# A change to a kernel

A Trainium2 kernel in Tile for eight cores. Each change is traced through the code before it is run; then its result is given, and at the end why.

## The inputs

From the reference program:

~~~python
kernel_name = 'mk_macaron_d2_jaxref_r8_bb349e'
~~~

The reference program's inputs, by name, type and shape, before any split over the cores:

~~~text
L0_attn_x: bfloat16 [16, 256, 128]
L0_attn_W_theta: bfloat16 [32, 128]
L0_attn_W_phi: bfloat16 [32, 128]
L0_attn_W_g: bfloat16 [128, 128]
L0_ffn_w1_w: bfloat16 [512, 128]
L0_ffn_w1_s: bfloat16 [512]
L0_ffn_w2_w: bfloat16 [512, 128]
L0_ffn_w2_s: bfloat16 [512]
L0_ffn_h1_w: bfloat16 [512, 512]
L0_ffn_h1_s: bfloat16 [512]
L0_ffn_h2_w: bfloat16 [512, 512]
L0_ffn_h2_s: bfloat16 [512]
L0_ffn_w3_w: bfloat16 [128, 512]
L0_ffn_w3_s: bfloat16 [128]
L1_attn_W_Q: bfloat16 [128, 128]
L1_attn_W_K: bfloat16 [128, 128]
L1_attn_W_V: bfloat16 [128, 128]
L1_attn_W_O: bfloat16 [128, 128]
L1_ffn_Wr: bfloat16 [8, 128]
L1_ffn_A: bfloat16 [8, 64, 128]
L1_ffn_Bw: bfloat16 [8, 128, 64]
~~~

## The kernel

This version passes the check below.

~~~python
import numpy as np
import ml_dtypes
from concourse import mybir
BF = mybir.dt.bfloat16
F32 = mybir.dt.float32
I32 = mybir.dt.int32
ACT = mybir.ActivationFunctionType
OP = mybir.AluOpType
AX = mybir.AxisListType
_SHARD = ("core_a", "core_b", "hbm")
SCALE = float(1.0 / np.sqrt(8.0))
SAFE = float(75.0 * np.sqrt(8.0))
def input_shard_spec():
    return {"L0_attn_x": (_SHARD, None, None)}
def _consts():
    p = np.arange(128)
    ident = np.eye(128)
    rot = np.zeros((128, 128))
    rot[p[1::2], p[0::2]] = -1.0
    rot[p[0::2], p[1::2]] = 1.0
    mneg = np.where(p[None, :] > p[:, None], -1e30, 0.0)
    head = (p[:, None] // 8 == np.arange(16)[None, :]).astype(np.float32)
    sel = np.repeat(p[:, None, None] % 32 == np.arange(4)[None, :, None], 128, axis=2).reshape(128, 512)
    b = np.concatenate([ident, rot, np.zeros((128, 128)), mneg, sel, head], axis=1).astype(ml_dtypes.bfloat16)
    onehot = 0.25 * (p[:, None] // 16 == np.arange(8)[None, :])
    half = (p[:, None] // 8 % 4 == np.arange(4)[None, :])
    k = (p % 8) // 2
    inv = 10000.0 ** (-2.0 * k / 8.0)
    ang = np.arange(256)[None, :] * inv[:, None]
    f = np.concatenate([onehot, half, np.cos(ang), np.sin(ang)], axis=1).astype(np.float32)
    return b, f
TICK = 3.4
LOW, HIGH = 3100, 4600
class View:
    def __init__(self, buf, steps=()):
        self.buf, self.steps = buf, steps
    def __getitem__(self, key):
        return View(self.buf, self.steps + (("[]", key, {}),))
    def rearrange(self, *a, **k):
        return View(self.buf, self.steps + (("rearrange", a, k),))
    def to_broadcast(self, *a, **k):
        return View(self.buf, self.steps + (("to_broadcast", a, k),))
    def real(self):
        ap = self.buf.place()
        for name, a, k in self.steps:
            ap = ap[a] if name == "[]" else getattr(ap, name)(*a, **k)
        return ap
    def box(self):
        key = next((a for name, a, _ in self.steps[:1] if name == "[]"), slice(None))
        key = key if isinstance(key, tuple) else (key,)
        out = []
        for i, n in enumerate(self.buf.shape):
            k = key[i] if i < len(key) else slice(None)
            out.append((k, k + 1) if isinstance(k, int) else (k.start or 0, n if k.stop is None else k.stop))
        return out
class Buf:
    def __init__(self, shape, dt, ap=None, banks=None, ready=0.0):
        self.shape, self.dt, self.ap, self.banks, self.ready = shape, dt, ap, banks, ready
        self.psum = ap is None or banks is not None
        self.lazy = ap is None
        self.bank, self.history, self.users = None, [], []
    def place(self):
        if not self.lazy:
            return self.ap
        b = self.banks[self.bank or 0]
        return b[:] if self.dt == F32 else b[:].bitcast(self.dt)
    def __getitem__(self, key):
        return View(self)[key]
class Op:
    def __init__(self, alts, deps, chain, lag):
        self.alts, self.deps, self.chain, self.lag = alts, deps, chain, lag
        self.succ, self.bufs, self.ready = [], set(), 0.0
class Scheduler:
    def __init__(self, nc):
        self.engines = {"PE": nc.tensor, "ACT": nc.scalar, "DVE": nc.vector, "POOL": nc.gpsimd}
        self.ops, self.chain, self.last = [], 0, None
    def __call__(self, key):
        return Recorder(self, key)
    def cost(self, key, m, views, kw):
        out, ins = views[0], [v for v in views[1:]]
        size = lambda v: int(np.prod(v.real().shape[1:]))
        n = max(size(v) for v in views)
        if key == "PE":
            return 0.028 if any(v.real().shape[0] == 32 for v in ins) else max(size(out), 122) * 0.00046
        if key == "ACT":
            return 0.055 + n * 0.00083 + (0.09 if any(isinstance(kw.get(k), View) for k in ("bias", "scale")) else 0.0)
        if key == "POOL":
            if "memset" in m:
                return 0.14
            if "dma" in m:
                return 0.5
            if OP.pow in kw["args"]:
                return 0.664
            return 0.58 if "affine" in m else 0.36 + n * 0.00124
        wide = any(v.buf.dt == F32 for v in views if size(v) > 16) or sum(size(v) > 16 for v in ins) > 1 or "bn" in m
        by = 0.06 if "scalar" in m and any(size(v) == 1 for v in ins) else 0.0
        if by and not wide and not any(v.buf.psum for v in views):
            return 0.125 + n * 0.00027
        if kw.get("strided"):
            return 0.335
        return 0.065 + by * (n > 16) + n * (0.00105 if wide else 0.00052 if any(v.buf.psum for v in views) else 0.00038)
    def columns(self, reads, writes):
        return int(np.prod(writes[0].real().shape[1:])) * reads[0].real().shape[0] / 128
    def call(self, key, m, a, k):
        out = a[0] if a else k["out"]
        views = [v for v in list(a) + list(k.values()) if isinstance(v, View)]
        writes = [out] + [k[n] for n in ("accum_out",) if n in k]
        reads = [v for v in views if not any(v is w for w in writes)]
        real = lambda v: v.real() if isinstance(v, View) else v
        fn = lambda: getattr(self.engines[key], m)(*[real(v) for v in a], **{n: real(v) for n, v in k.items()})
        info = {**k, "args": a, "strided": any("t p" in str(st) for st in out.steps)}
        return (key,), fn, reads, writes, self.cost(key, m, [out] + reads, info)
    def add(self, alts, reads, writes, lag=0.0):
        deps = {}
        bufs = set()
        for views, w in ((reads, False), (writes, True)):
            for v in views:
                bufs.add(v.buf)
                box = v.box()
                for op, b2, w2 in v.buf.history:
                    if v.buf.psum or ((w or w2) and all(a < d and c < b for (a, b), (c, d) in zip(box, b2))):
                        deps[op] = max(deps.get(op, 0), 1 if (w2 and not w) else 0)
        cols = self.columns(reads, writes) if alts[0][0] == ("PE",) else 0
        last = self.last
        keys = alts[0][0]
        if (last and len(alts) == 1 and keys == ("PE",) and last.alts[0][0] == ("PE",) and last.chain == self.chain
                and writes[0].buf.psum and writes[0].buf is last.out and set(deps) <= set(last.deps) | {last}
                and all(b.ready <= last.ready for b in bufs)):
            op = last
            fn0, c0 = op.alts[0][1], op.alts[0][2]
            fn1 = alts[0][1]
            op.alts = [(keys, lambda: (fn0(), fn1()), c0 + alts[0][2])]
            op.columns += cols
            op.n += 1
        else:
            op = Op(alts, deps, self.chain, lag)
            op.n = 1
            op.columns = cols
            self.ops.append(op)
        for b in bufs:
            op.bufs.add(b)
            op.ready = max(op.ready, b.ready)
            if op not in b.users:
                b.users.append(op)
        op.out = (writes or reads)[0].buf
        for views, w in ((reads, False), (writes, True)):
            for v in views:
                v.buf.history.append((op, v.box(), w))
        self.last = op
    def either(self, *calls):
        got = [self.call(*c) for c in calls]
        self.add([(g[0], g[1], g[4]) for g in got], got[0][2], got[0][3])
    def latency(self, p, pk, q, qk, raw):
        if pk == qk:
            return 0.0 if pk == ("PE",) or not raw else 0.12
        return 0.08 if pk == ("POOL",) else 0.2 if pk == ("PE",) else 0.16
    def tails(self):
        for op in self.ops:
            op.succ = []
        for op in self.ops:
            for d, raw in op.deps.items():
                if d is not op:
                    d.succ.append((op, raw))
        tail = {}
        for op in reversed(self.ops):
            c = min(a[2] for a in op.alts)
            tail[op] = c + op.lag + max((tail[q] + self.latency(op, op.alts[0][0], q, q.alts[0][0], r) for q, r in op.succ), default=0.0)
        return tail
    def run(self, prio, start, window):
        free = dict(start)
        left = {op: sum(d is not op for d in op.deps) for op in self.ops}
        users = {}
        banks = [(0.0, None, ())] * self.nbanks
        where, fin, order, cands = {}, {}, [], {}
        columns, used = [], {}
        def enter(op):
            cands[op] = [max([op.ready] + [fin[d][0] + self.latency(d, fin[d][1], op, a[0], raw) for d, raw in op.deps.items() if d is not op])
                         for a in op.alts]
        for op in self.ops:
            if not left[op]:
                enter(op)
        total = 0.0
        while cands:
            opts = []
            idle = [i for i, (_, b, _) in enumerate(banks) if b is None or users.get(b, 0) == len(b.users)]
            for op, ready in cands.items():
                new = [b for b in op.bufs if b.lazy and b not in where]
                t0 = 0.0
                if new:
                    if not idle:
                        continue
                    t0 = min(banks[i][0] for i in idle)
                best = None
                for a, r in zip(op.alts, ready):
                    t = max([r, t0] + [free[k] for k in a[0]])
                    if best is None or t + a[2] < best[0]:
                        best = (t + a[2], t, a)
                opts.append((best[1], best[2], op, best[0], new))
            if not opts:
                return None
            first = min(opts, key=lambda o: o[0])
            same = [o for o in opts if set(o[1][0]) & set(first[1][0]) and o[0] <= first[0] + window]
            t, a, op, end, new = max(same, key=lambda o: prio[o[2]])
            fill = None
            if "PE" in a[0]:
                gap = t - free["PE"] - 0.1
                columns = [c for c in columns if c[0] > t - TICK]
                have = sum(c[1] for c in columns)
                spare = [i for i in idle if banks[i][0] <= free["PE"] + 0.05]
                spare += [r for r in self.parked if used.get(r, 0.0) <= free["PE"] + 0.05 and r not in op.bufs]
                if spare and have < HIGH:
                    k = min(max(int(gap / 0.12), 0), -(-(HIGH - have) // 256))
                    forced = min(max(-(-(LOW - have) // 256) - k, 0), 3) if t > 7 else 0
                    if k + forced > 0:
                        fill = (spare[0], int(k + forced))
                        late = max(free["PE"] + (k + forced) * 0.12 - t, 0.0)
                        t, end = t + late, end + late
                        columns.append((t, 256 * (k + forced)))
                columns.append((end, op.columns))
            for b in new:
                i = min(idle, key=lambda i: banks[i][0])
                banks[i] = (0.0, b, ())
                where[b] = i
            for b in op.bufs:
                if b.lazy:
                    users[b] = users.get(b, 0) + 1
                    banks[where[b]] = (max(banks[where[b]][0], end + 0.2), b, ())
            for b in op.bufs:
                used[b] = end + 0.2
            for k in a[0]:
                free[k] = end
            fin[op] = (end + op.lag, a[0])
            total = max(total, end + op.lag)
            order.append((op, a, t, fill))
            del cands[op]
            for q, _ in op.succ:
                left[q] -= 1
                if not left[q]:
                    enter(q)
        return total, order, where
    def emit(self, result):
        total, order, where = result
        for b, i in where.items():
            b.bank = i
        for op, a, _, fill in order:
            for _ in range(fill[1] if fill else 0):
                self.filler(fill[0])
            a[1]()
class Recorder:
    def __init__(self, sched, key):
        self.sched, self.key = sched, key
    def __getattr__(self, m):
        def record(*a, **k):
            c = self.sched.call(self.key, m, a, k)
            self.sched.add([(c[0], c[1], c[4])], c[2], c[3], lag=2.2 if "dma" in m else 0.0)
        return record
def kernel(tc, ins, outs):
    nc = tc.nc
    out = outs[0]
    cb_np, cf_np = _consts()
    cb_d = nc.inline_tensor(cb_np, name="cbf")
    cf_d = nc.inline_tensor(cf_np, name="cff")
    with tc.sbuf_pool(name="wp", bufs=1) as wp, tc.psum_pool(name="pp", bufs=1) as pp:
        S = Scheduler(nc)
        T, A, V, G = S("PE"), S("ACT"), S("DVE"), S("POOL")
        resid = [Buf((128, 512), F32, ap=pp.tile([128, 512], F32, name=f"resid{b}")[:]) for b in range(2)]
        for r in resid:
            r.psum = True
        banks = [pp.tile([128, 512], F32, name=f"bank{i}") for i in range(6)]
        S.nbanks = len(banks)
        count = [0]
        def psum(dt=F32):
            return Buf((128, 512 if dt == F32 else 1024), dt, banks=banks)
        def sb(shape, dt, name, ready=0.0):
            count[0] += 1
            return Buf(tuple(shape), dt, ap=wp.tile(list(shape), dt, name=f"{name}_{count[0]}")[:], ready=ready)
        x_sb = sb([128, 4, 128], BF, "x_sb", 2.4)
        idt = sb([128, 128], BF, "idt", 1.7)
        cb = sb([128, 1040], BF, "cb", 9.0)
        cf = sb([128, 524], F32, "cf", 11.8)
        scs = [sb([128, 4 if i < 4 else 1], BF, "sc", r) for i, r in enumerate((2.8, 3.5, 4.1, 6.1, 7.7))]
        w1n = sb([128, 4, 128], BF, "w1n", 3.3)
        w2n = sb([128, 4, 128], BF, "w2n", 4.1)
        h1n = sb([128, 4, 512], BF, "h1n", 6.0)
        h2n = sb([128, 4, 512], BF, "h2n", 7.6)
        w3n = sb([128, 512], BF, "w3n", 8.1)
        wth = sb([128, 128], BF, "wth", 6.0)
        wph = sb([128, 128], BF, "wph", 6.0)
        wgn = sb([128, 128], BF, "wgn", 6.0)
        wqn = sb([128, 4, 128], BF, "wqn", 10.8)
        ann = sb([128, 4, 128], BF, "ann", 9.3)
        bwn = sb([128, 8, 64], BF, "bwn", 10.0)
        wrn = sb([128, 128], BF, "wrn", 6.0)
        nmT = [sb([128, 256], BF, "nmT") for b in range(2)]
        vag = [sb([128, 2, 16, 9], BF, "vag") for b in range(2)]
        neghalf = sb([128, 2], F32, "neghalf", 0.3)
        warm = sb([128, 1], BF, "warm")
        table = Buf((1,), F32, ap=warm.ap)
        ident = idt[:]
        rot, head = cb[:, 128:256], cb[:, 1024:1040]
        mneg = cb[:, 256:512]
        sel = lambda r, j: cb[r, 512 + 128 * j:640 + 128 * j]
        onehot, m4 = cf[:, 0:8], cf[:, 8:12]
        cossin = cf[:, 12:524]
        rows4 = lambda a: a[:, :].rearrange("(p t) i -> p t i", t=4)
        scol = lambda n: ins[f"L0_ffn_{n}_s"][:].rearrange("(p t) -> p t", t=4)
        nc.sync.dma_start(out=x_sb.ap.rearrange("p (b t) f -> p b t f", b=2),
                          in_=ins["L0_attn_x"][:, :, :].rearrange("b (p t) f -> p b t f", p=128))
        for i, n in enumerate(("w1", "w2")):
            nc.scalar.dma_start(out=scs[i].ap, in_=scol(n))
        nc.sync.dma_start(out=w1n.ap, in_=rows4(ins["L0_ffn_w1_w"]))
        nc.sync.dma_start(out=w2n.ap, in_=rows4(ins["L0_ffn_w2_w"]))
        nc.sync.dma_start(out=scs[2].ap, in_=scol("h1"))
        nc.sync.dma_start(out=h1n.ap, in_=rows4(ins["L0_ffn_h1_w"]))
        nc.sync.dma_start(out=scs[3].ap, in_=scol("h2"))
        nc.sync.dma_start(out=h2n.ap, in_=rows4(ins["L0_ffn_h2_w"]))
        nc.sync.dma_start(out=scs[4].ap, in_=ins["L0_ffn_w3_s"][:].rearrange("(t p) -> p t", p=128))
        nc.sync.dma_start(out=w3n.ap, in_=ins["L0_ffn_w3_w"][:, :])
        nc.sync.dma_start(out=cb.ap, in_=cb_d[:, :])
        nc.sync.dma_start(out=ann.ap, in_=ins["L1_ffn_A"][:, :, :].rearrange("e r h -> (e r) h").rearrange("(p t) h -> p t h", t=4))
        nc.sync.dma_start(out=bwn.ap, in_=ins["L1_ffn_Bw"][:, :, :].rearrange("e h r -> h e r"))
        for i, n in enumerate("QKVO"):
            nc.sync.dma_start(out=wqn.ap[:, i, :], in_=ins[f"L1_attn_W_{n}"][:, :])
        nc.sync.dma_start(out=cf.ap, in_=cf_d[:, :])
        one = wp.tile([128, 128], BF, name="one")
        nc.gpsimd.memset(one[:], 1.0)
        nc.gpsimd.affine_select(out=idt.ap, in_=one[:], pattern=[[1, 128]], compare_op=OP.is_equal,
                                fill=0.0, base=0, channel_multiplier=-1)
        nc.vector.memset(neghalf.ap, -0.5)
        nc.scalar.activation(warm.ap, neghalf.ap[:, 0:1], ACT.Gelu)
        def tok(b, t):
            return resid[b][:, 128 * t:128 * t + 128]
        def accum(b, t, lhsT, rhs):
            T.matmul(tok(b, t), lhsT=lhsT, rhs=rhs, start=False, stop=False, skip_group_check=True)
        def copy(dst, src):
            S.either(("DVE", "tensor_copy", (dst, src), {}), ("ACT", "copy", (dst, src), {}))
        def scaled(dst, src, by):
            S.either(("DVE", "tensor_scalar", (dst, src, by, None, OP.mult), {}),
                     ("ACT", "activation", (dst, src, ACT.Copy), {"scale": by}))
        def act(dst, src, func, **k):
            c = S.call("ACT", "activation", (dst, src, func), k)
            S.add([(c[0], c[1], c[4])], c[2] + [table[:]], c[3])
        def layernorm(b, src=None, natural=False):
            st = sb([128, 2, 6], F32, "st")
            mv = sb([128, 2, 2], F32, "mv")
            rs = sb([128, 2], F32, "rs")
            ve = sb([128, 2], F32, "ve")
            xc = sb([128, 2, 128], BF, "xc")
            xt = sb([128, 2, 128], BF, "xt")
            xn = sb([128, 256], BF, "xn")
            if src is None:
                src = [tok(b, t) for t in range(2)]
            for t in range(2):
                V.bn_stats(st[:, t, :], src[t])
            for t in range(2):
                V.bn_aggr(mv[:, t, :], st[:, t, :])
            V.tensor_scalar(ve[:], mv[:, :, 1], 1e-5, None, OP.add)
            G.tensor_tensor(rs[:], ve[:], neghalf[:], OP.pow)
            for t in range(2):
                S.either(("ACT", "activation", (xc[:, t, :], src[t], ACT.Identity), {"bias": mv[:, t, 0:1], "scale": -1.0}),
                         ("DVE", "tensor_scalar", (xc[:, t, :], src[t], mv[:, t, 0:1], -1.0, OP.subtract, OP.mult), {}))
            for t in range(2):
                scaled(xt[:, t, :], xc[:, t, :], rs[:, t:t + 1])
            ps = psum(BF)
            for t in range(2):
                T.transpose(ps[:, 128 * t:128 * t + 128], xt[:, t, :], ident)
            if natural:
                dst, ps = xn[:].rearrange("f (p t) -> f t p", t=2), ps[:, 0:256].rearrange("f (t p) -> f t p", t=2)
            else:
                dst, ps = xn[:], ps[:, 0:256]
            S.either(("DVE", "tensor_scalar", (dst, ps, -1.0, None, OP.mult), {}), ("ACT", "mul", (dst, ps, -1.0), {}))
            return xn
        dg = [sb([128, 4 if i < 4 else 1, 128], BF, "dg") for i in range(5)]
        wT = sb([128, 8, 128], BF, "wT")
        h1T = sb([128, 4, 512], BF, "h1T")
        h2T = sb([128, 4, 512], BF, "h2T")
        w3T = sb([128, 4, 128], BF, "w3T")
        wgT = sb([128, 256], BF, "wgT")
        wtT = sb([128, 128], BF, "wtT")
        bwT = sb([128, 4, 128], BF, "bwT")
        woT = sb([128, 2, 128], BF, "woT")
        wrT = sb([128, 8], BF, "wrT")
        wqT = sb([128, 4, 128], BF, "wqT")
        flat = lambda a: a.rearrange("p a b -> p (a b)")
        def diag(i):
            n = 4 if i < 4 else 1
            a = (dg[i][:, :, :], ident.rearrange("p (o f) -> p o f", o=1).to_broadcast([128, n, 128]),
                 scs[i][:, :].rearrange("p (n o) -> p n o", o=1).to_broadcast([128, n, 128]), OP.mult)
            S.either(("DVE", "tensor_tensor", a, {}), ("POOL", "tensor_tensor", a, {}))
        def scaled_T(blocks, diags, dst, half=False):
            ps = psum()
            for i, (blk_, d) in enumerate(zip(blocks, diags)):
                T.matmul(ps[:, 128 * i:128 * i + 128], lhsT=blk_, rhs=d, start=True, stop=True)
            src = ps[:, 0:128 * len(blocks)]
            if half:
                S.either(("DVE", "tensor_scalar", (dst, src, 0.5, None, OP.mult), {}), ("ACT", "mul", (dst, src, 0.5), {}))
            else:
                copy(dst, src)
        def prep_w(nat, i, half):
            diag(i)
            scaled_T([nat[:, t, :] for t in range(4)], [dg[i][:, t, :] for t in range(4)], flat(wT[:, 4 * i:4 * i + 4, :]), half)
        def prep_h(nat, i, dst):
            diag(i)
            for k in range(4):
                scaled_T([nat[:, t, k::4] for t in range(4)], [dg[i][:, t, :] for t in range(4)], dst[:, k, :])
        def prep_w3():
            diag(4)
            scaled_T([w3n[:, t::4] for t in range(4)], [dg[4][:, 0, :]] * 4, flat(w3T[:]), True)
        def late_loads():
            for t in (wth, wph, wrn):
                G.memset(t[:], 0.0)
            G.dma_start(out=wgn[:], in_=ins["L0_attn_W_g"][:, :])
            G.dma_start(out=wph[0:32, :], in_=ins["L0_attn_W_phi"][:, :])
            G.dma_start(out=wth[0:32, :], in_=ins["L0_attn_W_theta"][:, :])
            G.dma_start(out=wrn[0:8, :], in_=ins["L1_ffn_Wr"][:, :])
            for b in range(2):
                G.memset(nmT[b][:], 0.0)
                G.memset(vag[b][:, :, :, 8:9], 1.0)
        def prep_a1():
            ps = psum(BF)
            for t, w in enumerate((wph, wgn, wth)):
                T.transpose(ps[:, 128 * t:128 * t + 128], w[:], ident)
            copy(wgT[:], ps[:, 0:256])
            copy(wtT[:], ps[:, 256:384])
        def prep_l1():
            ps = psum(BF)
            bf = bwn[:].rearrange("p e r -> p (e r)")
            for t in range(4):
                T.transpose(ps[:, 128 * t:128 * t + 128], bf[:, t::4], ident)
            copy(flat(bwT[:]), ps[:, 0:512])
            ps = psum(BF)
            for t, w in enumerate((wqn[:, 2, :], wqn[:, 3, :], wrn[:])):
                T.transpose(ps[:, 128 * t:128 + 128 * t], w, ident)
            copy(flat(woT[:]), ps[:, 0:256])
            copy(wrT[:], ps[:, 256:264])
            pq = psum()
            for i in range(2):
                T.matmul(pq[:, 256 * i:256 * i + 128], lhsT=wqn[:, i, :], rhs=ident, start=True, stop=True)
                T.matmul(pq[:, 256 * i + 128:256 * i + 256], lhsT=wqn[:, i, :], rhs=rot, start=True, stop=True)
            copy(flat(wqT[:]), pq[:])
        def ffn(xn, b):
            g = sb([128, 4, 256], BF, "g")
            for hf in range(2):
                pa, pb = psum(), psum()
                th = sb([128, 512], F32, "th")
                for i in range(2):
                    T.matmul(pa[:, 256 * i:256 * i + 256], lhsT=wT[:, 2 * hf + i, :], rhs=xn[:], start=True, stop=True)
                act(th[:], pa[:], ACT.Tanh, scale=0.5)
                for i in range(2):
                    T.matmul(pb[:, 256 * i:256 * i + 256], lhsT=wT[:, 4 + 2 * hf + i, :], rhs=xn[:], start=True, stop=True)
                V.scalar_tensor_tensor(th[:], th[:], 1.0, pa[:], OP.add, OP.mult)
                V.tensor_tensor(flat(g[:, 2 * hf:2 * hf + 2, :]), th[:], pb[:], OP.mult)
            src = g
            for wt, name in ((h1T, "a1"), (h2T, "a2")):
                ps = [psum(), psum()]
                dst = sb([128, 4, 256], BF, name)
                for kts in ((0, 1), (2, 3)):
                    for hf in range(2):
                        for kt in kts:
                            for i in range(2):
                                m = 2 * hf + i
                                T.matmul(ps[hf][:, 256 * i:256 * i + 256], lhsT=wt[:, kt, 128 * m:128 * m + 128],
                                         rhs=src[:, kt, :], start=(kt == 0 and i == 0), stop=(kt == 3), skip_group_check=True)
                        if kts[0]:
                            act(flat(dst[:, 2 * hf:2 * hf + 2, :]), ps[hf][:], ACT.Gelu)
                src = dst
            for kp in range(2):
                for t in range(2):
                    for kt in (2 * kp, 2 * kp + 1):
                        accum(b, t, src[:, kt, 128 * t:128 * t + 128], w3T[:, kt, :])
        def attn1(xn, b):
            ps, ps2, ps3 = psum(), psum(), psum()
            pg = sb([128, 2, 256], BF, "pg")
            tht = sb([128, 256], BF, "tht")
            mm = sb([128, 128], BF, "mm")
            T.matmul(ps[:, 0:256], lhsT=xn[:, 0:128], rhs=wgT[:], start=True, stop=True)
            copy(pg[:, 0, :], ps[:, 0:256])
            T.matmul(ps2[:, 0:256], lhsT=xn[:, 128:256], rhs=wgT[:], start=True, stop=True)
            T.matmul(ps2[:, 256:512], lhsT=wtT[:], rhs=xn[:], start=True, stop=True)
            copy(pg[:, 1, :], ps2[:, 0:256])
            copy(tht[:], ps2[:, 256:512])
            for t in range(2):
                T.matmul(ps3[:, 0:128], lhsT=pg[:, t, 0:128], rhs=pg[:, t, 128:256], start=(t == 0), stop=(t == 1))
            r = float(1.0 / np.sqrt(128.0))
            S.either(("DVE", "tensor_scalar", (mm[:], ps3[:, 0:128], r, None, OP.mult), {}), ("ACT", "mul", (mm[:], ps3[:, 0:128], r), {}))
            for t in range(2):
                accum(b, t, tht[:, 128 * t:128 * t + 128], mm[:])
        def moe(xn, b):
            ps = psum()
            mx = sb([128, 8], F32, "mx")
            lg = sb([128, 8], F32, "lg")
            nm = sb([128, 1], F32, "nm")
            tg = sb([128, 8], F32, "tg")
            gm = sb([128, 8], F32, "gm")
            gs = sb([128, 8], F32, "gs")
            gate = sb([128, 1], F32, "gate")
            bg = sb([128, 4, 128], BF, "bg")
            wm = sb([128, 128], BF, "wm")
            T.matmul(ps[:, 0:8], lhsT=xn[:, 0:1].to_broadcast([128, 128]), rhs=wrT[:], start=True, stop=True)
            V.max(mx[:], ps[:, 0:8])
            V.tensor_copy(lg[:], ps[:, 0:8])
            V.tensor_scalar(nm[:], mx[:, 0:1], mx[:, 1:2], -0.5, OP.add, OP.mult)
            A.activation(tg[:], lg[:], ACT.Tanh, bias=nm[:])
            V.scalar_tensor_tensor(gm[:], lg[:], mx[:, 1:2], onehot, OP.is_ge, OP.mult)
            V.scalar_tensor_tensor(gs[:], tg[:], 1.0, gm[:], OP.add, OP.mult, accum_out=gate[:])
            V.tensor_scalar(flat(bg[:]), flat(bwT[:]), gate[:], None, OP.mult)
            ps = psum()
            for t in range(4):
                T.matmul(ps[:, 0:128], lhsT=ann[:, t, :], rhs=bg[:, t, :], start=(t == 0), stop=(t == 3))
            V.scalar_tensor_tensor(wm[:], ident, 0.5, ps[:, 0:128], OP.mult, OP.add)
            for t in range(2):
                accum(b, t, xn[:, 128 * t:128 * t + 128], wm[:])
        qk = [sb([128, 2, 256], BF, "qk") for b in range(2)]
        km = [sb([128, 4, 256], BF, "km") for b in range(2)]
        def qkv(xn, b):
            sq = sb([128, 2, 256], BF, "sqk")
            pv = psum()
            for i in (1, 0):
                ps = psum()
                tmp = sb([128, 512], F32, "ropet")
                for r in range(2):
                    T.matmul(ps[:, 256 * r:256 * r + 256], lhsT=wqT[:, 2 * i + r, :], rhs=xn[:], start=True, stop=True)
                V.tensor_tensor(tmp[:], ps[:], cossin, OP.mult)
                A.square(sq[:, i, :], ps[:, 0:256])
                a = (qk[b][:, i, :], tmp[:, 0:256], tmp[:, 256:512], OP.add)
                S.either(("DVE", "tensor_tensor", a, {}), ("POOL", "tensor_tensor", a, {}))
            for t in range(2):
                T.matmul(pv[:, 128 * t:128 * t + 128], lhsT=xn[:, 128 * t:128 * t + 128], rhs=woT[:, 0, :], start=True, stop=True)
            copy(vag[b][:, :, :, 0:8], pv[:, 0:256].rearrange("p (t h d) -> p t h d", t=2, d=8))
            pn = psum()
            for i in range(2):
                for t in range(2):
                    T.matmul(pn[:, 32 * i + 16 * t:32 * i + 16 * t + 16], lhsT=sq[:, i, 128 * t:128 * t + 128], rhs=head,
                             start=True, stop=True)
            for j in range(4):
                scaled(km[b][:, j, :], qk[b][:, 1, :], m4[:, j:j + 1])
            nrm = sb([128, 1], BF, "nrm")
            V.tensor_reduce(nrm[:], pn[:, 0:64], AX.X, OP.max)
            pt = psum(BF)
            T.transpose(pt[0:1, 0:128], nrm[:], ident)
            bound = sb([1, 1], F32, "bound")
            safe = sb([1, 1], I32, "safe")
            V.tensor_reduce(bound[:], pt[0:1, 0:128], AX.X, OP.max)
            V.tensor_scalar(safe[:], bound[:], SAFE, None, OP.is_le)
            return safe
        def guard(b, safe):
            mx = sb([128, 2, 128], BF, "mx1")
            ps = psum()
            def emit():
                rv = nc.values_load(safe.ap, engines=[mybir.EngineType.PE, mybir.EngineType.DVE], min_val=0, max_val=1)
                with tc.If(rv == 0):
                    true_max(b, mx.ap, ps.place())
            S.add([(("PE", "DVE"), emit, 0.7)], [safe[:], qk[b][:], km[b][:], ident, mneg], [nmT[b][:], ps[:], mx[:]])
        def true_max(b, mx, ps):
            q, k = qk[b].ap, km[b].ap
            nc.vector.memset(mx, 0.0)
            for g in range(4):
                r = slice(32 * g, 32 * g + 32)
                for j0, nj, qt in ((0, 4, 0), (0, 2, 1), (2, 2, 1)):
                    nk = 128 * (qt + 1)
                    nc.tensor.matmul(ps, lhsT=idt.ap, rhs=cb.ap[:, 512 - nk:512].rearrange("p (o s) -> p o s", o=1).to_broadcast([128, nj, nk]),
                                     start=True, stop=False, skip_group_check=True)
                    nc.tensor.matmul(ps, lhsT=q[r, 0, 128 * qt:128 * qt + 128], rhs=k[r, j0:j0 + nj, 0:nk],
                                     start=False, stop=True, skip_group_check=True)
                    nc.vector.tensor_reduce(mx[:, qt, 32 * g + j0:32 * g + j0 + nj], ps.rearrange("p (j k) -> p j k", j=nj), AX.X, OP.max)
            for t in range(2):
                nc.tensor.matmul(ps[:, 128 * t:128 * t + 128], lhsT=mx[:, t, :], rhs=idt.ap, start=True, stop=True)
            nc.vector.tensor_scalar(nmT[b].ap, ps[:, 0:256], -1.0, None, OP.mult)
        on = [sb([128, 2, 16, 8], BF, "on") for b in range(2)]
        def softmax_v(b, safe):
            started = []
            oT = sb([128, 256], BF, "oT")
            rec = sb([128, 2, 16, 1], F32, "rec")
            po = psum()
            po4 = po[:, 0:288].rearrange("p (t s) -> p t s", t=2).rearrange("p t (h d) -> p t h d", d=9)
            def scores(kt, qt, gp):
                bk = [psum(), psum()]
                for j in range(4):
                    for i, g in enumerate((2 * gp, 2 * gp + 1)):
                        r = slice(32 * g, 32 * g + 32)
                        T.matmul(bk[i][:, 128 * j:128 * j + 128], lhsT=km[b][r, j, 128 * kt:128 * kt + 128],
                                 rhs=qk[b][r, 0, 128 * qt:128 * qt + 128], start=(j == 0), stop=False, skip_group_check=True)
                return bk
            def exps(pt, kt, qt, gp, bk):
                for j in range(4):
                    for i, g in enumerate((2 * gp, 2 * gp + 1)):
                        r = slice(32 * g, 32 * g + 32)
                        T.matmul(bk[i][:, 128 * j:128 * j + 128], lhsT=sel(r, j), rhs=nmT[b][r, 128 * qt:128 * qt + 128],
                                 start=False, stop=True, skip_group_check=True)
                for i, g in enumerate((2 * gp, 2 * gp + 1)):
                    dst = pt[:, 4 * g:4 * g + 4, :]
                    act(dst, bk[i][:].rearrange("p (j k) -> p j k", j=4), ACT.Exp, scale=SCALE)
                    if kt == qt:
                        G.affine_select(out=dst, in_=dst, pattern=[[0, 4], [1, 128]], compare_op=OP.is_ge,
                                        fill=0.0, base=0, channel_multiplier=-1)
            def av(pt, kt, qt, hs):
                for h in hs:
                    T.matmul(po[:, 144 * qt + 9 * h:144 * qt + 9 * h + 9], lhsT=pt[:, h, :], rhs=vag[b][:, kt, h, :],
                             start=not started, stop=False, skip_group_check=True)
                    started.append(1)
            def norm(t):
                V.reciprocal(rec[:, t], po4[:, t, :, 8:9])
                V.tensor_tensor(on[b][:, t], po4[:, t, :, 0:8], rec[:, t].to_broadcast([128, 16, 8]), OP.mult)
                o = po[:, 288:416] if t == 0 else po[:, 0:128]
                T.matmul(o, lhsT=on[b][:, t].rearrange("p h d -> p (h d)"), rhs=ident, start=(t == 1), stop=True, skip_group_check=True)
                copy(oT[:, 128 * t:128 * t + 128], o)
            pts = {n: sb([128, 16, 128], BF, "p" + n) for n in ("00", "11", "01")}
            sc0 = [scores(0, 0, 0), scores(0, 0, 1)]
            guard(b, safe)
            for gp in range(2):
                exps(pts["00"], 0, 0, gp, sc0[gp])
            for gp in range(2):
                exps(pts["11"], 1, 1, gp, scores(1, 1, gp))
            for q in range(2):
                av(pts["00"], 0, 0, range(8 * q, 8 * q + 8))
            norm(0)
            for gp in range(2):
                exps(pts["01"], 0, 1, gp, scores(0, 1, gp))
            for q in range(2):
                av(pts["11"], 1, 1, range(8 * q, 8 * q + 8))
            for q in range(4):
                av(pts["01"], 0, 1, range(4 * q, 4 * q + 4))
            norm(1)
            for t in range(2):
                accum(b, t, oT[:, t::2], woT[:, 1, :])
        mine = sb([128, 2, 256], BF, "mine")
        every = wp.tile([128, 2, 8, 256], BF, name="every")
        def send(b):
            copy(mine[:, b, :], resid[b][:, 0:256])
            S.add([(("POOL",), lambda: cc.remote_dma_broadcast_einops(
                every[:, b], mine.ap[:, b, :], remote_sem=cc.sems[b], repeat="R p f -> S p R f"), 1.46)], [mine[:, b, :]], [], lag=5.0)
        for i in range(4):
            T.matmul(tok(i // 2, i % 2), lhsT=ident, rhs=x_sb[:, i, :], start=(i % 2 == 0), stop=False, skip_group_check=True)
        xns = [layernorm(b, [x_sb[:, 2 * b + t, :] for t in range(2)]) for b in range(2)]
        prep_w(w1n, 0, False)
        prep_w(w2n, 1, True)
        prep_h(h1n, 2, h1T)
        prep_h(h2n, 3, h2T)
        prep_w3()
        late_loads()
        prep_a1()
        prep_l1()
        for b in range(2):
            S.chain = b
            ffn(xns[b], b)
            attn1(layernorm(b), b)
            ffn(layernorm(b), b)
        c = S.call("ACT", "activation", (warm[:], neghalf[:, 0:1], ACT.Exp), {})
        S.add([(c[0], c[1], 1.4)], c[2], c[3] + [table[:]])
        for b in range(2):
            S.chain = b
            moe(layernorm(b), b)
            safe = qkv(layernorm(b, natural=True), b)
            softmax_v(b, safe)
            moe(layernorm(b), b)
            send(b)
        def filler(i):
            parked = isinstance(i, Buf)
            o = i.ap[:, 256:512] if parked else banks[i][:, 0:256]
            nc.tensor.matmul(o.rearrange("p (o f) -> p o f", o=2), lhsT=idt.ap,
                             rhs=idt.ap.rearrange("p (o f) -> p o f", o=1).to_broadcast([128, 2, 128]),
                             start=not parked, stop=not parked, skip_group_check=parked)
        S.filler, S.parked = filler, resid
        tails = S.tails()
        best = None
        rng = np.random.default_rng(0)
        for it in range(20):
            lead = 0.0 if it == 0 else rng.uniform(0.0, 12.0)
            noise = 0.0 if it == 0 else rng.uniform(0.0, 2.0)
            prio = {op: t + (lead if op.chain == 0 else 0.0) + noise * rng.standard_normal() for op, t in tails.items()}
            got = S.run(prio, {"PE": 4.0, "ACT": 3.05, "DVE": 0.3, "POOL": 1.65}, 0.0 if it == 0 else rng.uniform(0.0, 0.15))
            if got and (best is None or got[0] < best[0]):
                best = got
        with tc.collective(replica_groups=[list(range(8))], shared_outs=[every[:, 0], every[:, 1]], sems=2) as cc:
            ET = mybir.EngineType
            with tc.manual_schedule(engines={ET.PE, ET.Activation, ET.DVE, ET.Pool}):
                for _ in range(20):
                    nc.tensor.matmul(banks[5][:, 0:128], lhsT=idt.ap, rhs=idt.ap, start=True, stop=True)
                S.emit(best)
            for b in range(2):
                cc.wait_inc(cc.sems[b], 16, acquire=[every[:, b]])
                nc.sync.dma_start(out=out[:, :, :].rearrange("(r b) (p t) f -> p b r (t f)", r=8, p=128)[:, b], in_=every[:, b])
~~~

## The check

Each version is built for the chip and then run in the instruction-level simulator with its race detector on. The run must end, and the outputs must be finite and agree with the reference within bounds. A version can fail by a data race, a semaphore race, a deadlock, NaN or inf, wrong values, a read of memory that it has not written, or a refusal by the build. The simulator fills memory that was never written with NaN and refuses most reads of bytes that still belong to an earlier tile. Tile gives a tile its slot at its first write; tiles of one tag take their slots in the order in which the code first writes them, while other ready work may be reordered; a deadlock over slots is found when the kernel is built.

## Change 1, to the kernel above

~~~diff
--- before.py
+++ after.py
@@ -20,7 +20,7 @@
     rot[p[0::2], p[1::2]] = 1.0
     mneg = np.where(p[None, :] > p[:, None], -1e30, 0.0)
     head = (p[:, None] // 8 == np.arange(16)[None, :]).astype(np.float32)
-    sel = np.repeat(p[:, None, None] % 32 == np.arange(4)[None, :, None], 128, axis=2).reshape(128, 512)
+    sel = np.repeat(p[:, None, None] == np.arange(4)[None, :, None], 128, axis=2).reshape(128, 512)
     b = np.concatenate([ident, rot, np.zeros((128, 128)), mneg, sel, head], axis=1).astype(ml_dtypes.bfloat16)
     onehot = 0.25 * (p[:, None] // 16 == np.arange(8)[None, :])
     half = (p[:, None] // 8 % 4 == np.arange(4)[None, :])
@@ -73,7 +73,11 @@
 class Scheduler:
     def __init__(self, nc):
         self.engines = {"PE": nc.tensor, "ACT": nc.scalar, "DVE": nc.vector, "POOL": nc.gpsimd}
-        self.ops, self.chain, self.last = [], 0, None
+        self.ops, self.chain, self.last, self.open = [], 0, None, None
+    def __enter__(self):
+        self.open = []
+    def __exit__(self, *exc):
+        self.open = None
     def __call__(self, key):
         return Recorder(self, key)
     def cost(self, key, m, views, kw):
@@ -81,12 +85,14 @@
         size = lambda v: int(np.prod(v.real().shape[1:]))
         n = max(size(v) for v in views)
         if key == "PE":
-            return 0.028 if any(v.real().shape[0] == 32 for v in ins) else max(size(out), 122) * 0.00046
+            if size(out) <= 16:
+                return 0.026
+            return 0.04 if any(v.real().shape[0] == 32 for v in ins) else max(size(out), 122) * 0.00049
         if key == "ACT":
             return 0.055 + n * 0.00083 + (0.09 if any(isinstance(kw.get(k), View) for k in ("bias", "scale")) else 0.0)
         if key == "POOL":
             if "memset" in m:
-                return 0.14
+                return 0.1 + n * 0.0006
             if "dma" in m:
                 return 0.5
             if OP.pow in kw["args"]:
@@ -123,10 +129,15 @@
         cols = self.columns(reads, writes) if alts[0][0] == ("PE",) else 0
         last = self.last
         keys = alts[0][0]
-        if (last and len(alts) == 1 and keys == ("PE",) and last.alts[0][0] == ("PE",) and last.chain == self.chain
+        join = self.open and self.open[0]
+        if join:
+            for d in deps:
+                if d is not join:
+                    join.deps[d] = max(join.deps.get(d, 0), deps[d])
+        if join or (last and len(alts) == 1 and keys == ("PE",) and last.alts[0][0] == ("PE",) and last.chain == self.chain
                 and writes[0].buf.psum and writes[0].buf is last.out and set(deps) <= set(last.deps) | {last}
                 and all(b.ready <= last.ready for b in bufs)):
-            op = last
+            op = join or last
             fn0, c0 = op.alts[0][1], op.alts[0][2]
             fn1 = alts[0][1]
             op.alts = [(keys, lambda: (fn0(), fn1()), c0 + alts[0][2])]
@@ -137,6 +148,8 @@
             op.n = 1
             op.columns = cols
             self.ops.append(op)
+            if self.open is not None:
+                self.open.append(op)
         for b in bufs:
             op.bufs.add(b)
             op.ready = max(op.ready, b.ready)
@@ -291,7 +304,7 @@
         ann = sb([128, 4, 128], BF, "ann", 9.3)
         bwn = sb([128, 8, 64], BF, "bwn", 10.0)
         wrn = sb([128, 128], BF, "wrn", 6.0)
-        nmT = [sb([128, 256], BF, "nmT") for b in range(2)]
+        nm = [sb([128, 2, 512], BF, "nm") for b in range(2)]
         vag = [sb([128, 2, 16, 9], BF, "vag") for b in range(2)]
         neghalf = sb([128, 2], F32, "neghalf", 0.3)
         warm = sb([128, 1], BF, "warm")
@@ -299,7 +312,7 @@
         ident = idt[:]
         rot, head = cb[:, 128:256], cb[:, 1024:1040]
         mneg = cb[:, 256:512]
-        sel = lambda r, j: cb[r, 512 + 128 * j:640 + 128 * j]
+        sel = cb[:, 512:1024].rearrange("p (g s) -> p g s", g=4)
         onehot, m4 = cf[:, 0:8], cf[:, 8:12]
         cossin = cf[:, 12:524]
         rows4 = lambda a: a[:, :].rearrange("(p t) i -> p t i", t=4)
@@ -414,7 +427,7 @@
             G.dma_start(out=wth[0:32, :], in_=ins["L0_attn_W_theta"][:, :])
             G.dma_start(out=wrn[0:8, :], in_=ins["L1_ffn_Wr"][:, :])
             for b in range(2):
-                G.memset(nmT[b][:], 0.0)
+                G.memset(nm[b][:], 0.0)
                 G.memset(vag[b][:, :, :, 8:9], 1.0)
         def prep_a1():
             ps = psum(BF)
@@ -550,7 +563,7 @@
                 rv = nc.values_load(safe.ap, engines=[mybir.EngineType.PE, mybir.EngineType.DVE], min_val=0, max_val=1)
                 with tc.If(rv == 0):
                     true_max(b, mx.ap, ps.place())
-            S.add([(("PE", "DVE"), emit, 0.7)], [safe[:], qk[b][:], km[b][:], ident, mneg], [nmT[b][:], ps[:], mx[:]])
+            S.add([(("PE", "DVE"), emit, 0.7)], [safe[:], qk[b][:], km[b][:], ident, mneg], [nm[b][:], ps[:], mx[:]])
         def true_max(b, mx, ps):
             q, k = qk[b].ap, km[b].ap
             nc.vector.memset(mx, 0.0)
@@ -564,8 +577,9 @@
                                      start=False, stop=True, skip_group_check=True)
                     nc.vector.tensor_reduce(mx[:, qt, 32 * g + j0:32 * g + j0 + nj], ps.rearrange("p (j k) -> p j k", j=nj), AX.X, OP.max)
             for t in range(2):
-                nc.tensor.matmul(ps[:, 128 * t:128 * t + 128], lhsT=mx[:, t, :], rhs=idt.ap, start=True, stop=True)
-            nc.vector.tensor_scalar(nmT[b].ap, ps[:, 0:256], -1.0, None, OP.mult)
+                for j in range(4):
+                    nc.tensor.matmul(ps[0:4, 128 * j:128 * j + 128], lhsT=mx[:, t, j::32], rhs=idt.ap, start=True, stop=True)
+                nc.vector.tensor_scalar(nm[b].ap[0:4, t, :], ps[0:4, :], -1.0, None, OP.mult)
         on = [sb([128, 2, 16, 8], BF, "on") for b in range(2)]
         def softmax_v(b, safe):
             started = []
@@ -575,18 +589,16 @@
             po4 = po[:, 0:288].rearrange("p (t s) -> p t s", t=2).rearrange("p t (h d) -> p t h d", d=9)
             def scores(kt, qt, gp):
                 bk = [psum(), psum()]
-                for j in range(4):
-                    for i, g in enumerate((2 * gp, 2 * gp + 1)):
-                        r = slice(32 * g, 32 * g + 32)
-                        T.matmul(bk[i][:, 128 * j:128 * j + 128], lhsT=km[b][r, j, 128 * kt:128 * kt + 128],
-                                 rhs=qk[b][r, 0, 128 * qt:128 * qt + 128], start=(j == 0), stop=False, skip_group_check=True)
+                with S:
+                    for j in range(4):
+                        for i, g in enumerate((2 * gp, 2 * gp + 1)):
+                            r = slice(32 * g, 32 * g + 32)
+                            T.matmul(bk[i][:, 128 * j:128 * j + 128], lhsT=km[b][r, j, 128 * kt:128 * kt + 128],
+                                     rhs=qk[b][r, 0, 128 * qt:128 * qt + 128], start=(j == 0), stop=False, skip_group_check=True)
                 return bk
             def exps(pt, kt, qt, gp, bk):
-                for j in range(4):
-                    for i, g in enumerate((2 * gp, 2 * gp + 1)):
-                        r = slice(32 * g, 32 * g + 32)
-                        T.matmul(bk[i][:, 128 * j:128 * j + 128], lhsT=sel(r, j), rhs=nmT[b][r, 128 * qt:128 * qt + 128],
-                                 start=False, stop=True, skip_group_check=True)
+                for i, g in enumerate((2 * gp, 2 * gp + 1)):
+                    T.matmul(bk[i][:], lhsT=sel[:, g, :], rhs=nm[b][:, qt, :], start=False, stop=True, skip_group_check=True)
                 for i, g in enumerate((2 * gp, 2 * gp + 1)):
                     dst = pt[:, 4 * g:4 * g + 4, :]
                     act(dst, bk[i][:].rearrange("p (j k) -> p j k", j=4), ACT.Exp, scale=SCALE)
~~~

### Trace

1. The hunks, in order.
 - `_consts`: `sel` loses `% 32`; shape stays (128, 512).
 - `Scheduler`: `open`, `__enter__`, `__exit__` are added.
 - `cost`: PE and POOL memset estimates change, so only the searched schedule changes.
 - `add`: `join` merges every op recorded inside `with S:` into the first one.
 - `nmT` [128,256] becomes `nm` [128,2,512], two tiles; `sel` becomes a View [128,4,128]; the memset is renamed.
 - `guard` and `true_max`: outputs go to `nm`, through `ps[0:4, ...]`.
 - `scores`: the eight matmuls go inside `with S:`, over two lazy banks. `exps`: eight K=32 matmuls become two K=128 matmuls of 512 columns.

2. The new `sel`. `p == arange(4)` gives 1 only at row g of block g, for p = 0..3. `cb[:, 512:1024].rearrange("p (g s) -> p g s", g=4)` matches the reshape order. `View.box` takes the first step, columns 512:1024, and `real` replays the rest. The concatenation is still 128*4+512+16 = 1040 columns, equal to the `cb` tile. Correct.

3. The new `exps` matmul: out[s, 128j+q] = sum over p of sel[p,g,s] * nm[p,qt,128j+q] = nm[g,qt,128j+q]. The output is [128,512] fp32, one 2 KiB bank, and K is 128 on both operands. Rows 4..127 of `nm` meet zero weights and were written by `G.memset(nm[b][:], 0.0)`, which covers the whole tile, so no unwritten NaN enters. The arithmetic is right if `bk[i]` owns its bank.

4. `true_max`: `mx[:, t, j::32]` for j=0 picks columns 0,32,64,96; for j=3 it picks 3,35,67,99. That is four columns, one per g, matching the write at `32 * g + j0`. The output `ps[0:4, 128*j:...]` then holds mx[q,t,32g+j] at row g. Each of the four has `start=True`, clearing bits but not data over disjoint columns, with nothing accumulated, so the bank ends correct. The negated copy from PSUM into `nm[b].ap[0:4, t, :]` is fp32 PSUM to bf16 SBUF on DVE, which is legal. The t=1 matmuls reuse the bank after the t=0 copy reads it, on one tile whose accesses are tracked. Closed.

5. `add` with `join`. At `__enter__`, `open` is `[]`, so `join` is falsy. The first score matmul writes a fresh `bk[0]`, which cannot be `last.out`, so a new `Op` is made and appended to `open`. The other seven take `op = join`, and their foreign deps are merged. `fn0` and `fn1` are locals of each call, so the lambdas run in code order. `join` never becomes its own dep. Does a later op join by accident? After the block `op.out` is `bk[1]`, and the next write in `exps` is `bk[0]`, so `writes[0].buf is last.out` is false. Ordering in the graph is sound.

6. What does the merged op carry? `for b in bufs: op.bufs.add(b)` puts `km`, `qk`, `bk[0]` and `bk[1]` into one `op.bufs`. Both `bk` buffers are lazy (`ap=None`). In the old code a PE op joined only when `writes[0].buf is last.out`, so an op brought in at most one new lazy buffer. For example, `psum()` in `scaled_T` or `qkv` is first written by an op whose other buffers are SBUF, and `guard` adds one `ps`.

7. How does `run` place two new buffers? `new = [b for b in op.bufs if b.lazy and b not in where]` now has length 2. The gate is `if not idle: continue`, asking for one idle bank only. Then comes the placement loop:
 `i = min(idle, key=lambda i: banks[i][0])`, `banks[i] = (0.0, b, ())`, `where[b] = i`.
 `idle` was computed once at the top of the pass and is not shrunk in the loop.

8. By hand with idle = [1, 4], times 30.2 and 31.0. First buffer: min is bank 1; banks[1] becomes (0.0, first, ()). Second buffer: the keys are now 0.0 for bank 1 and 31.0 for bank 4; min is bank 1 again. Could another bank also be at 0.0? Only a never-used one; `min` takes the first least element, and bank i was itself first in the preceding pick, so the tie returns the same i. With one idle bank the result is also the same. Hence `where[bk0] == where[bk1]` on each `scores` call, for every priority draw.

9. Does anything later separate them? `emit` does `b.bank = i` from `where`, and `place` returns `self.banks[self.bank or 0]`. Both therefore resolve to one physical 2 KiB tile.

10. What the machine then executes for `scores(0, 0, 0)`, g = 0 and 1:
 - j=0, i=0: rows 0:32, columns 0:128, start=True.
 - j=0, i=1: rows 32:64, the same columns, start=True, clearing the bank's bits and overwriting.
 - j=1, i=0: columns 128:256 with bits clear, overwrite. j=1, i=1: same columns, bits set, adds.
 - j=3: the same, rows 0:32 and then rows 32:64 add.
 Column block 0 holds group 1 only, and blocks 1..3 hold sums of two heads. Both `act(dst, ...)` calls would read that mixture.

11. Is the pair also a conflict? Row slices 0:32 and 32:64 are different row tiles of the PE array. The Trainium skill's TensorE page says such tiles run concurrently, and its PSUM page says different row tiles may not access one bank at the same time, that software must synchronise them, and that this raises a collision. Both instructions sit on the PE queue inside one `alts` lambda, with no wait or full-array matmul between them. Queue order alone does not separate these writes. In `true_max` row groups also share `ps`, but each is separated by the K=128 `mneg` matmul and a reduce, so that use differs.

12. A further effect: a bank carries one owner label, `banks[where[b]] = (..., b, ())`. Once `bk[0]` has all its users while it is the label, the bank counts as idle although `bk[1]` still has its `exps` and exp pending. Another buffer may then take the bank early. This is possible, depends on the schedule, and only adds wrong data.

13. Remaining places: `nm` growth is 1.5 KiB per partition per tile, small. Inside `moe` a local `nm` shadows the outer list only there; `guard`, `true_max` and `softmax_v` see the outer list. The cost edits touch timing estimates only.

14. Weighing. The certain fault is the double placement of `bk[0]` and `bk[1]` in one bank. Its first visible form is two concurrent row tiles writing the same bytes of a PSUM bank with nothing ordering them, met at the first `scores` matmuls, well before any output compare. If the detector does not model row tiles, mixed head scores would show as wrong values at the end. The forecast is a PSUM bank conflict, with wrong values second.

Verdict before the run: it fails with a data race (chance of passing: 4 in 100).

### Result

The version failed with a data race.

~~~text
concourse.bass_interp.WorkerRaceCondition: Worker process crashed during simulation: 1 (exit code 1), 2 (exit code 1), 3 (exit code 1), 4 (exit code 1), 5 (exit code 1), 6 (exit code 1), 7 (exit code 1), 8 (exit code 1)
Worker 1 raised bass_rust.PsumBankConflict: PSUM bank conflict (core 0): PE WRITE(bank1_103) and the earlier PE WRITE(bank1_103) both use PSUM bank 3, partitions 0-31, and nothing orders them: the earlier instruction is PE instruction #766 and engine PE is only synchronized with PE instructions through #762. PSUM collision: two Tensor Engine matmuls from different row tiles (stationary operands at SBUF partitions 0 and 32, tiling mode 32x128) write the same PSUM bank quadrant (partitions 0-127 and 0-127) without ordering. The PE array runs different row tiles of one tiling mode concurrently; o [cut]
Prior Instruction I-1019 :  PE Matmult out=[dt.float32@bank1_103_set:[[512, 128], [1, 128]]] in=[dt.bfloat16@qk_43_174_set:[[512, 32], [1, 128]], dt.bfloat16@km_45_176_set:[[1024, 32], [1, 128]]] start_tensor_calc=True stop_tensor_calc=False tile_size=(32, 128) tile_position=(0, 0) ldweights=False  layer=timed_kernel
Current Instruction I-1020 :  PE Matmult out=[dt.float32@bank1_103_set:[[512, 128], [1, 128]]] in=[dt.bfloat16@qk_43_174_set+16384:[[512, 32], [1, 128]], dt.bfloat16@km_45_176_set+32768:[[1024, 32], [1, 128]]] start_tensor_calc=True stop_tensor_calc=False tile_size=(32, 128) tile_position=(32, 0) ldweights=False  layer=timed_kernel
Prior Instruction Traceback:
File "kernel.py", line 691, in kernel
S.emit(best)
File "kernel.py", line 261, in emit
a[1]()
File "kernel.py", line 143, in <lambda>
op.alts = [(keys, lambda: (fn0(), fn1()), c0 + alts[0][2])]
File "kernel.py", line 
~~~

## Trying a fix

Steps 7 and 8 already locate it: bank1_103, written by I-1019 at tile (0, 0) and I-1020 at tile (32, 0), is both score buffers' shared bank; the message is cut afterwards. `run` must require `len(new)` idle banks, time the last one needed, and consume each bank it assigns.

~~~diff
--- before.py
+++ after.py
@@ -201,7 +201,7 @@
                 t0 = 0.0
                 if new:
-                    if not idle:
+                    if len(idle) < len(new):
                         continue
-                    t0 = min(banks[i][0] for i in idle)
+                    t0 = sorted(banks[i][0] for i in idle)[len(new) - 1]
                 best = None
                 for a, r in zip(op.alts, ready):
@@ -233,4 +233,5 @@
             for b in new:
                 i = min(idle, key=lambda i: banks[i][0])
+                idle.remove(i)
                 banks[i] = (0.0, b, ())
                 where[b] = i
~~~

Each score pair now gets two distinct banks, so every bank sees one 32-row group, followed by a K=128 matmul and the exp read. The new risk is the search: a pair needs two of six banks at once, and two chains can hold all six before `guard` gets one. Such a draw returns None; twenty draws make a complete failure unlikely. The new `nm` path reads only written rows, so values should hold. Chance of passing: 88 in 100.

The patched version passed the check.

The run confirms that the patched version passes, though it was not run on a chip; neither hunk was tested alone. The patch cures the fault: each score buffer gets its own bank, and the joined matmuls stay. It gives up starting the pair when one bank is idle. In the forecast, "every bank sees one 32-row group" holds only for each use of a bank as a score buffer: `true_max` writes four row groups into `ps`, separated as step 11 says.

## Why change 1 failed

Different row tiles of one tiling mode may not access one PSUM bank and quadrant at once, and queue order does not separate them: the rule is in the message and in the Trainium skill's PSUM page. Before the change the two buffers were first written by separate ops, each placed in its own pass, so they could not share a bank while both were in use. A chip would be harmed: the skill measured error 1004 at four or more fp32 columns per matmul.

The trace in hindsight. The forecast was right. Steps 7 and 8 decided it, and step 11 supplied the row-tile rule; the message confirms them.

Step 10's "Column block 0 holds group 1 only, and blocks 1..3 hold sums of two heads" is false only if taken as the chip's result: it assumes serial execution of writes that step 11 calls concurrent.

The result settles step 14's doubt whether the detector models row tiles. Step 12's early reuse of the bank was not seen in a run; the patched version gives each buffer its own label, so it is gone there.

To carry over. When a change merges recorded operations so that one can bring in two unplaced buffers, check that the allocator removes each chosen bank before the next pick and demands enough free banks; writes from two row tiles of one tiling mode into one PSUM bank and quadrant need more than queue order.
